# Semaphore starting credits for the gelu scratch tiles and the y0 accumulators in the layer-0 MLP loop, with the matching wait values

A Trainium2 kernel in raw Bass, reviewed for correctness before it was run.

## The reference

~~~python
import numpy as np
import jax
import jax.numpy as jnp
def _softmax(x, axis=-1):
    return jax.nn.softmax(x, axis=axis)
def _gelu(x):
    return jax.nn.gelu(x, approximate=True)
def _silu(x):
    return jax.nn.silu(x)
def _sigmoid(x):
    return jax.nn.sigmoid(x)
def _layernorm(x, axis=-1, eps=1e-05):
    m = jnp.mean(x, axis=axis, keepdims=True)
    v = jnp.var(x, axis=axis, keepdims=True)
    return (x - m) / jnp.sqrt(v + eps)
def _scatter_add(tgt, idx, src, axis=0):
    return tgt.at[idx].add(src)
def _segment_sum(src, seg, n):
    return jax.ops.segment_sum(src, seg, n)
kernel_name = 'mk_cond_seq_d4_seqx_r4_9f18e1'
def setup_inputs(seed: int=0):
    np.random.seed(seed)
    _w = jnp.asarray
    def _rec_inputs():
        import jax
        import jax.numpy as jnp
        _rk = jax.random.key(seed)
        x = 0.5 + 0.2887 * jax.random.normal(jax.random.fold_in(_rk, 1), (4, 512, 512), jnp.float32)
        _lenS = 512 - jax.random.randint(jax.random.fold_in(_rk, 7), (4,), 0, max(1, 512 // 4) + 1, jnp.int32)
        _lenS2 = 512 - jax.random.randint(jax.random.fold_in(_rk, 8), (4,), 0, max(1, 512 // 4) + 1, jnp.int32)
        itok_B_17_1546 = jax.random.randint(jax.random.fold_in(_rk, 12), (4,), 17, 1547, jnp.int32)
        itok_B_1_2 = jax.random.randint(jax.random.fold_in(_rk, 13), (4,), 1, 3, jnp.int32)
        return (x, itok_B_17_1546, itok_B_1_2, _lenS)
    x, itok_B_17_1546, itok_B_1_2, _lenS = _rec_inputs()
    def _L0_cond_setup():
        import jax, jax.numpy as jnp
        import numpy as np
        B, T, V = (8, 128, 512)
        H = 4 * V
        key = jax.random.key(seed)
        ks = jax.random.split(key, 16)
        s = lambda n: 1.0 / np.sqrt(n)
        inp = {'x': jax.random.uniform(ks[0], (B, T, V), dtype=jnp.float32), 'lens': jax.random.randint(ks[1], (B,), 1, T, dtype=jnp.int64), 'target_codes': jax.random.randint(ks[2], (B,), 0, V, dtype=jnp.int64), 'Wq': jax.random.normal(ks[3], (V, V), jnp.float32) * s(V), 'Wk': jax.random.normal(ks[4], (V, V), jnp.float32) * s(V), 'Wv': jax.random.normal(ks[5], (V, V), jnp.float32) * s(V), 'Wp': jax.random.normal(ks[6], (V, V), jnp.float32) * s(V), 'bp': jnp.zeros((V,), jnp.float32), 'cW1': jax.random.normal(ks[7], (V, H), jnp.float32) * s(V), 'cb1': jnp.zeros((H,), jnp.float32), 'cW2': jax.random.normal(ks[8], (H, V), jnp.float32) * s(H), 'cb2': jnp.zeros((V,), jnp.float32), 'mW1': jax.random.normal(ks[9], (2 * V, H), jnp.float32) * s(2 * V), 'mb1': jnp.zeros((H,), jnp.float32), 'mW2': jax.random.normal(ks[10], (H, V), jnp.float32) * s(H), 'mb2': jnp.zeros((V,), jnp.float32)}
        return inp
    _L0_cond_all = _L0_cond_setup()
    _L0_cond_in = {k: v for k, v in _L0_cond_all.items() if k in ('Wq', 'Wk', 'Wv', 'Wp', 'bp', 'cW1', 'cb1', 'cW2', 'cb2', 'mW1', 'mb1', 'mW2', 'mb2')}
    del _L0_cond_all
    def _L1_cond_setup():
        import jax, jax.numpy as jnp
        import numpy as np
        B, S, H = (8, 512, 512)
        BN = 256
        E = 3
        LN_EPS = 1e-05
        key = jax.random.key(seed)
        ks = jax.random.split(key, 8)
        stream = jax.random.randint(ks[0], (B,), 0, E, dtype=jnp.int32)
        hidden_states = jax.random.normal(ks[1], (B, S, H), dtype=jnp.float32)
        W_down = jax.random.normal(ks[2], (E, H, BN), dtype=jnp.float32) * 0.02
        b_down = jnp.zeros((E, BN), dtype=jnp.float32)
        W_up = jax.random.normal(ks[3], (E, BN, H), dtype=jnp.float32) * 0.02
        b_up = jnp.zeros((E, H), dtype=jnp.float32)
        ln_w = jnp.ones((E, H), dtype=jnp.float32)
        ln_b = jnp.zeros((E, H), dtype=jnp.float32)
        return {'stream': stream, 'hidden_states': hidden_states, 'W_down': W_down, 'b_down': b_down, 'W_up': W_up, 'b_up': b_up, 'ln_w': ln_w, 'ln_b': ln_b}
    _L1_cond_all = _L1_cond_setup()
    _L1_cond_in = {k: v for k, v in _L1_cond_all.items() if k in ('W_down', 'b_down', 'W_up', 'b_up', 'ln_w', 'ln_b')}
    del _L1_cond_all
    def _L2_cond_setup():
        import jax, jax.numpy as jnp
        import numpy as np
        H = 512
        K = 256
        R = 3
        B = 8
        S = 512
        LN_EPS = 1e-05
        key = jax.random.key(seed)
        ks = jax.random.split(key, 8)
        sd_d = 1.0 / np.sqrt(H)
        sd_u = 1.0 / np.sqrt(K)
        return {'role': jax.random.randint(ks[0], (B,), 0, R), 'hidden_states': jax.random.normal(ks[1], (B, S, H), dtype=jnp.float32), 'W_down': jax.random.uniform(ks[2], (R, H, K), jnp.float32, -sd_d, sd_d), 'b_down': jax.random.uniform(ks[3], (R, K), jnp.float32, -sd_d, sd_d), 'W_up': jax.random.uniform(ks[4], (R, K, H), jnp.float32, -sd_u, sd_u), 'b_up': jax.random.uniform(ks[5], (R, H), jnp.float32, -sd_u, sd_u), 'gamma': jnp.ones((R, H), jnp.float32), 'beta': jnp.zeros((R, H), jnp.float32)}
    _L2_cond_all = _L2_cond_setup()
    _L2_cond_in = {k: v for k, v in _L2_cond_all.items() if k in ('W_down', 'b_down', 'W_up', 'b_up', 'gamma', 'beta')}
    del _L2_cond_all
    def _L3_cond_setup():
        import jax, jax.numpy as jnp
        import numpy as np
        H = 512
        K = 256
        R = 3
        B = 8
        S = 512
        LN_EPS = 1e-05
        key = jax.random.key(seed)
        ks = jax.random.split(key, 8)
        sd_d = 1.0 / np.sqrt(H)
        sd_u = 1.0 / np.sqrt(K)
        return {'role': jax.random.randint(ks[0], (B,), 0, R), 'hidden_states': jax.random.normal(ks[1], (B, S, H), dtype=jnp.float32), 'W_down': jax.random.uniform(ks[2], (R, H, K), jnp.float32, -sd_d, sd_d), 'b_down': jax.random.uniform(ks[3], (R, K), jnp.float32, -sd_d, sd_d), 'W_up': jax.random.uniform(ks[4], (R, K, H), jnp.float32, -sd_u, sd_u), 'b_up': jax.random.uniform(ks[5], (R, H), jnp.float32, -sd_u, sd_u), 'gamma': jnp.ones((R, H), jnp.float32), 'beta': jnp.zeros((R, H), jnp.float32)}
    _L3_cond_all = _L3_cond_setup()
    _L3_cond_in = {k: v for k, v in _L3_cond_all.items() if k in ('W_down', 'b_down', 'W_up', 'b_up', 'gamma', 'beta')}
    del _L3_cond_all
    return {'x': x, 'itok_B_17_1546': itok_B_17_1546, 'itok_B_1_2': itok_B_1_2, '_lenS': _lenS, 'L0_cond_Wq': _L0_cond_in['Wq'], 'L0_cond_Wk': _L0_cond_in['Wk'], 'L0_cond_Wv': _L0_cond_in['Wv'], 'L0_cond_Wp': _L0_cond_in['Wp'], 'L0_cond_bp': _L0_cond_in['bp'], 'L0_cond_cW1': _L0_cond_in['cW1'], 'L0_cond_cb1': _L0_cond_in['cb1'], 'L0_cond_cW2': _L0_cond_in['cW2'], 'L0_cond_cb2': _L0_cond_in['cb2'], 'L0_cond_mW1': _L0_cond_in['mW1'], 'L0_cond_mb1': _L0_cond_in['mb1'], 'L0_cond_mW2': _L0_cond_in['mW2'], 'L0_cond_mb2': _L0_cond_in['mb2'], 'L1_cond_W_down': _L1_cond_in['W_down'], 'L1_cond_b_down': _L1_cond_in['b_down'], 'L1_cond_W_up': _L1_cond_in['W_up'], 'L1_cond_b_up': _L1_cond_in['b_up'], 'L1_cond_ln_w': _L1_cond_in['ln_w'], 'L1_cond_ln_b': _L1_cond_in['ln_b'], 'L2_cond_W_down': _L2_cond_in['W_down'], 'L2_cond_b_down': _L2_cond_in['b_down'], 'L2_cond_W_up': _L2_cond_in['W_up'], 'L2_cond_b_up': _L2_cond_in['b_up'], 'L2_cond_gamma': _L2_cond_in['gamma'], 'L2_cond_beta': _L2_cond_in['beta'], 'L3_cond_W_down': _L3_cond_in['W_down'], 'L3_cond_b_down': _L3_cond_in['b_down'], 'L3_cond_W_up': _L3_cond_in['W_up'], 'L3_cond_b_up': _L3_cond_in['b_up'], 'L3_cond_gamma': _L3_cond_in['gamma'], 'L3_cond_beta': _L3_cond_in['beta']}
def reference(x, itok_B_17_1546, itok_B_1_2, _lenS, L0_cond_Wq, L0_cond_Wk, L0_cond_Wv, L0_cond_Wp, L0_cond_bp, L0_cond_cW1, L0_cond_cb1, L0_cond_cW2, L0_cond_cb2, L0_cond_mW1, L0_cond_mb1, L0_cond_mW2, L0_cond_mb2, L1_cond_W_down, L1_cond_b_down, L1_cond_W_up, L1_cond_b_up, L1_cond_ln_w, L1_cond_ln_b, L2_cond_W_down, L2_cond_b_down, L2_cond_W_up, L2_cond_b_up, L2_cond_gamma, L2_cond_beta, L3_cond_W_down, L3_cond_b_down, L3_cond_W_up, L3_cond_b_up, L3_cond_gamma, L3_cond_beta):
    import jax
    import jax.numpy as jnp
    def _L0_cond_ref(x, lens, target_codes, Wq, Wk, Wv, Wp, bp, cW1, cb1, cW2, cb2, mW1, mb1, mW2, mb2):
        import jax, jax.numpy as jnp
        import numpy as np
        B, T, V = (8, 128, 512)
        H = 4 * V
        scale = V ** (-0.5)
        q = x @ Wq
        k = x @ Wk
        v = x @ Wv
        attn = jnp.einsum('btd,bTd->btT', q, k) * scale
        attn = jax.nn.softmax(attn, axis=-1)
        attn_out = jnp.einsum('btT,bTd->btd', attn, v) @ Wp + bp
        target_embed = jax.nn.one_hot(target_codes, V, dtype=x.dtype)[:, None, :]
        cms_out = jax.nn.gelu(attn_out @ cW1 + cb1, approximate=False) @ cW2 + cb2
        cms_out = cms_out + target_embed
        concat = jnp.concatenate([attn_out, cms_out], axis=-1)
        modifier = jax.nn.gelu(concat @ mW1 + mb1, approximate=False) @ mW2 + mb2
        out = jnp.clip(x + cms_out + modifier, 0.0, 1.0)
        return out
    def _L1_cond_ref(stream, hidden_states, W_down, b_down, W_up, b_up, ln_w, ln_b):
        import jax, jax.numpy as jnp
        import numpy as np
        B, S, H = (8, 512, 512)
        BN = 256
        E = 3
        LN_EPS = 1e-05
        Wd = W_down[stream]
        bd = b_down[stream]
        Wu = W_up[stream]
        bu = b_up[stream]
        g = ln_w[stream]
        b = ln_b[stream]
        residual = hidden_states
        h = jnp.einsum('bsh,bhk->bsk', hidden_states, Wd) + bd[:, None, :]
        h = jax.nn.gelu(h, approximate=False)
        h = jnp.einsum('bsk,bkh->bsh', h, Wu) + bu[:, None, :]
        h = residual + h
        mean = jnp.mean(h, axis=-1, keepdims=True)
        var = jnp.mean(jnp.square(h - mean), axis=-1, keepdims=True)
        h = (h - mean) * jax.lax.rsqrt(var + LN_EPS)
        return h * g[:, None, :] + b[:, None, :]
    def _L2_cond_ref(role, hidden_states, W_down, b_down, W_up, b_up, gamma, beta):
        import jax, jax.numpy as jnp
        import numpy as np
        H = 512
        K = 256
        R = 3
        B = 8
        S = 512
        LN_EPS = 1e-05
        h = jnp.einsum('bsh,bhk->bsk', hidden_states, W_down[role]) + b_down[role][:, None, :]
        h = jax.nn.gelu(h, approximate=False)
        u = jnp.einsum('bsk,bkh->bsh', h, W_up[role]) + b_up[role][:, None, :]
        y = hidden_states + u
        mean = jnp.mean(y, axis=-1, keepdims=True)
        var = jnp.mean(jnp.square(y - mean), axis=-1, keepdims=True)
        yn = (y - mean) * jax.lax.rsqrt(var + LN_EPS)
        return yn * gamma[role][:, None, :] + beta[role][:, None, :]
    def _L3_cond_ref(role, hidden_states, W_down, b_down, W_up, b_up, gamma, beta):
        import jax, jax.numpy as jnp
        import numpy as np
        H = 512
        K = 256
        R = 3
        B = 8
        S = 512
        LN_EPS = 1e-05
        h = jnp.einsum('bsh,bhk->bsk', hidden_states, W_down[role]) + b_down[role][:, None, :]
        h = jax.nn.gelu(h, approximate=False)
        u = jnp.einsum('bsk,bkh->bsh', h, W_up[role]) + b_up[role][:, None, :]
        y = hidden_states + u
        mean = jnp.mean(y, axis=-1, keepdims=True)
        var = jnp.mean(jnp.square(y - mean), axis=-1, keepdims=True)
        yn = (y - mean) * jax.lax.rsqrt(var + LN_EPS)
        return yn * gamma[role][:, None, :] + beta[role][:, None, :]
    x = _L0_cond_ref(x, _lenS, itok_B_17_1546, L0_cond_Wq, L0_cond_Wk, L0_cond_Wv, L0_cond_Wp, L0_cond_bp, L0_cond_cW1, L0_cond_cb1, L0_cond_cW2, L0_cond_cb2, L0_cond_mW1, L0_cond_mb1, L0_cond_mW2, L0_cond_mb2)
    x = _L1_cond_ref(itok_B_1_2, x, L1_cond_W_down, L1_cond_b_down, L1_cond_W_up, L1_cond_b_up, L1_cond_ln_w, L1_cond_ln_b)
    x = _L2_cond_ref(itok_B_1_2, x, L2_cond_W_down, L2_cond_b_down, L2_cond_W_up, L2_cond_b_up, L2_cond_gamma, L2_cond_beta)
    x = _L3_cond_ref(itok_B_1_2, x, L3_cond_W_down, L3_cond_b_down, L3_cond_W_up, L3_cond_b_up, L3_cond_gamma, L3_cond_beta)
    return x
_drawn_inputs = setup_inputs
def setup_inputs(seed=0):
    import zlib
    import numpy as np
    out = dict(_drawn_inputs(seed))
    spreads = {'L0_cond_bp': (0.0, 0.1),
     'L0_cond_cb1': (0.0, 0.1),
     'L0_cond_cb2': (0.0, 0.1),
     'L0_cond_mb1': (0.0, 0.1),
     'L0_cond_mb2': (0.0, 0.1),
     'L1_cond_b_down': (0.0, 0.1),
     'L1_cond_b_up': (0.0, 0.1),
     'L1_cond_ln_w': (1.0, 0.2),
     'L1_cond_ln_b': (0.0, 0.1),
     'L2_cond_gamma': (1.0, 0.2),
     'L2_cond_beta': (0.0, 0.1),
     'L3_cond_gamma': (1.0, 0.2),
     'L3_cond_beta': (0.0, 0.1)}
    factors = {'L0_cond_Wq': 8.0, 'L0_cond_Wk': 8.0, 'L2_cond_b_down': 7.194, 'L3_cond_b_down': 7.015}
    for name, (base, spread) in spreads.items():
        noise = np.random.default_rng([zlib.crc32(name.encode()), seed]).standard_normal(out[name].shape)
        drawn = base * np.exp(spread * noise) if base else spread * noise
        out[name] = jnp.asarray(drawn.astype(out[name].dtype))
    for name, factor in factors.items():
        out[name] = (out[name] * factor).astype(out[name].dtype)
    return out
~~~

## The kernel before

This version passed the check below.

Parts that the change does not touch are left out, as marked.

~~~python
from contextlib import ExitStack
import concourse.bass as bass
from concourse import mybir
F32 = mybir.dt.float32
F32R = mybir.dt.float32r
I32 = mybir.dt.int32
ALU = mybir.AluOpType
ACT = mybir.ActivationFunctionType
AX = mybir.AxisListType
P = 128
B = 4
S = 512
V = 512
H = 4 * V
KB = 256
LAYERS = 3
EXPERTS = 3
DT = V // P
MT = KB // P
HT = H // P
SCALE = V ** -0.5
EPS = 1e-5
W1 = DT * P + V
W2 = 2 * DT * P + V
NSLOT = 4
BANKS = 8
KiB = 1024
def build(nc, wts, xin, bias_in, codes_in, experts_in, mlp1, mlp2, wd_all, wu_all, pp_all, gb_all,
          bup_all, out):
    ctx = ExitStack()
    with ctx:
        base = -(-nc.sbuf_base // 64) * 64
        def at(name, kib, shape, dt=F32):
            return nc.alloc_sbuf_tensor_at(name, shape, dt, offset=base + int(kib * KiB))
        def sem(name):
            return ctx.enter_context(nc.semaphore(name))
# ... lines 37 to 69 left out
        NB_BIAS = 2 * HT + 3 * DT
# ... lines 71 to 92 left out
        psum = ctx.enter_context(nc.psum_tensor("psum", [P, BANKS, 512], F32))
        bank = [psum[:, i, :] for i in range(BANKS)]
        ACC = [bank[4 + d] for d in range(DT)]
        DOWN = [bank[0], bank[1]]
        UP = [bank[2 + i] for i in range(DT)]
        TR = [bank[6], bank[7]]
        ROWS = bank[0:DT]
        def f(ap):
            return ap.bitcast(F32)
        s_w = [sem(f"weight_{n}_landed") for n in ("v", "p", "q", "k")]
        s_x = sem("x_rows_landed")
# ... lines 104 to 107 left out
        s_cast = sem("codes_and_iota_cast")
        s_cbias = sem("cms_bias_ready")
        s_wp = sem("wp_hi_ready")
        s_wpl = sem("wp_split")
        bank_full = sem("bank_full")
        act_done = sem("act_done")
        dve_done = sem("dve_done")
        s_rmax = sem("row_max_found")
        s_nmax = sem("neg_row_max_ready")
        s_rinv = sem("row_sum_inverted")
        s_raw = [sem(f"raw_tile_landed_{i}") for i in range(NSLOT)]
        w_slot_free = sem("weight_slot_free")
        up_full = sem("up_bank_full")
        w_hi_done = sem("weight_hi_done")
        w_lo_done = sem("weight_lo_done")
        w_lo_pool = sem("weight_lo_done_pool")
        gelu_done = sem("gelu_done")
        g_hi_done = sem("g_hi_done")
        g_lo_done = sem("g_lo_done")
        s_acc1 = sem("cms_accumulated")
        s_acc2 = sem("modifier_accumulated")
        cms_hi_done = sem("cms_hi_done")
        cms_lo_done = sem("cms_lo_done")
        cms_added = sem("cms_added")
        mod_added = sem("modifier_added")
        y0_done = sem("y0_done")
        t_rawd = [sem(f"raw_down_landed_{i}") for i in range(2)]
        t_rawu = [sem(f"raw_up_landed_{i}") for i in range(2)]
        t_pp = [sem(f"unit_columns_landed_{i}") for i in range(B)]
        t_bc = [sem(f"unit_rows_landed_{i}") for i in range(2)]
        t_bup0 = sem("first_up_bias_landed")
        t_rows_full = sem("y0_rows_full")
        t_res_done = sem("y0_residual_done")
        t_yhi = sem("y_hi_done")
        t_ylo = sem("y_lo_done")
        t_yf = sem("y_scaled")
        t_down = sem("down_full")
        t_hf = sem("h_gelu_done")
        t_hhi = sem("h_hi_done")
        t_hlo = sem("h_lo_done")
        t_wdhi = sem("wd_hi_done")
        t_wdlo = sem("wd_lo_done")
        t_wuhi = sem("wu_hi_done")
        t_wulo = sem("wu_lo_done")
        t_up = sem("up_full")
        t_z = sem("z_summed")
        t_bn = sem("z_stats_taken")
        t_mv = sem("mean_var_ready")
        t_ve = sem("var_eps_ready")
        t_rstd = sem("rstd_ready")
        t_nmr = sem("shift_ready")
        t_zn = sem("z_normalised")
        t_tr = sem("transposed_full")
        t_bsum = sem("beta_sum_ready")
        t_rmul = sem("row_scaled")
        t_res = sem("row_result_ready")
        s_half = sem("minus_half_ready")
        s_ident0 = sem("identity_cleared")
        s_out = sem("output_stored")
        J_WV, J_WQ, J_WK, J_X0, J_VP, J_G, J_U0, J_V0, J_S0 = (4 * i for i in range(9))
        J_LOOP = 36
        JX, JPT, JU, JPV, JV, JS = (J_LOOP + 4 * i for i in range(6))
        PER = 24
        J_PT3 = J_LOOP + 3 * PER
        J_PV3 = J_PT3 + DT
        J_END = J_PV3 + DT
        SLOTS0 = NSLOT
        def w_ready(t, b, q=0):
            return 30 * b + 4 * q + t - 1
        block = ctx.enter_context(nc.Block())
        @block.sync
        def _(sp):
            for i in range(4):
                sp.dma_start(w_raw4[:, i, :, :], wts[i]).then_inc(s_w[i], 16)
            sp.dma_start(xrows[:, :, :], xin[0]).then_inc(s_x, 16)
            sp.dma_start(bias, bias_in).then_inc(s_small, 16)
            sp.dma_start(codes_i[:, :], codes_in.to_broadcast([P, B])).then_inc(s_small, 16)
            sp.dma_start(experts[:, :], experts_in).then_inc(s_idx, 16)
            sp.wait_ge(s_idx, 16)
            ex = [sp.value_load(experts[0:1, b:b + 1], min_val=0, max_val=EXPERTS - 1)
                  for b in range(B)]
            sp.wait_ge(bank_full, J_X0 + DT)
            sp.dma_start(xrows[:, :, :], xin[1]).then_inc(s_x, 16)
            with sp.Fori(0, 2) as b:
                sp.wait_ge(bank_full, b * PER + JX + DT)
                sp.dma_start(xrows[:, :, :], xin[bass.ds(b + 2, 1)].rearrange("o p k n -> p (o k) n")).then_inc(s_x, 16)
            sp.wait_ge(bank_full, J_PT3 + DT)
            with sp.Fori(0, B) as b:
                with sp.Fori(0, HT // NSLOT) as q:
                    for j in range(NSLOT):
                        if j == 2:
                            sp.wait_ge(bank_full, J_END)
                        sp.wait_ge(up_full, b * (2 * HT) + q * NSLOT + (j + 1))
                        sp.dma_start(raw[j][:, 0:W1], mlp1[bass.ds(q * NSLOT + j, 1)].rearrange("o p n -> (o p) n")).then_inc(s_raw[j], 16)
                with sp.Fori(0, HT // NSLOT) as q:
                    for j in range(NSLOT):
                        sp.wait_ge(up_full, b * (2 * HT) + q * NSLOT + (HT + j + 1))
                        sp.dma_start(raw[j][:, 0:W2], mlp2[bass.ds(q * NSLOT + j, 1)].rearrange("o p n -> (o p) n")).then_inc(s_raw[j], 16)
            def unit_loads(u, layer, b, first=False):
                row = layer * EXPERTS + ex[b]
                if not first:
                    sp.wait_ge(t_wdlo, u - 1)
                sp.dma_start(raw_d[b % 2][:, :, :], wd_all[bass.ds(row, 1)].rearrange("o p k n -> p (o k) n")).then_inc(t_rawd[b % 2], 16)
                if not first:
                    sp.wait_ge(t_wulo, u - 1)
                sp.dma_start(raw_u[b % 2][:, :, :], wu_all[bass.ds(row, 1)].rearrange("o p k n -> p (o k) n")).then_inc(t_rawu[b % 2], 16)
            def unit_columns(u, layer, b):
                if u >= B:
                    sp.wait_ge(t_yf, (u - 4) * DT + DT)
                row = layer * EXPERTS + ex[b]
                sp.dma_start(pp[:, b, :], pp_all[bass.ds(row, 1)].rearrange("o p n -> (o p) n")).then_inc(t_pp[b], 16)
            def unit_rows(u, layer, b):
                if u >= 2:
                    sp.wait_ge(t_res, (u - 2) * DT + DT)
                row = layer * EXPERTS + ex[b]
                sp.dma_start(bc[b % 2][:, 0:2, :], gb_all[bass.ds(row, 1)].to_broadcast([P, 2, V])).then_inc(t_bc[b % 2], 16)
                if layer < LAYERS - 1:
                    sp.dma_start(bc[b % 2][:, 2, :], bup_all[bass.ds(row + EXPERTS, 1)].to_broadcast([P, V])).then_inc(t_bc[b % 2], 16)
            TOT = 2 * HT * B
            sp.wait_ge(w_lo_done, 30 * B)
            sp.wait_ge(w_slot_free, SLOTS0 + TOT - 2)
            unit_loads(0, 0, 0, first=True)
            unit_loads(1, 0, 1, first=True)
            for b in range(B):
                sp.dma_start(bup0[:, b, :], bup_all[bass.ds(ex[b], 1)].to_broadcast([P, V])).then_inc(t_bup0, 16)
                unit_columns(b, 0, b)
            unit_rows(0, 0, 0)
            unit_loads(2, 0, 2)
            sp.wait_ge(w_slot_free, SLOTS0 + TOT)
            unit_rows(1, 0, 1)
            unit_loads(3, 0, 3)
            for u in range(4, 14):
                if u < 12:
                    unit_loads(u, u // B, u % B)
                    unit_columns(u, u // B, u % B)
# ... lines 243 to 247 left out
            sp.wait_ge(s_out, 16 * B * DT)
        @block.tensor
        def _(pe):
            def mm3(ps, lw, rw, first, last):
                nc.tensor.matmul(ps, lw(0), rw(0), start=first, stop=False)
                nc.tensor.matmul(ps, lw(0), rw(1), start=False, stop=False)
                return nc.tensor.matmul(ps, lw(1), rw(0), start=False, stop=last)
            def bank_wait(n):
                pe.wait_ge(dve_done, n - (BANKS - 1))
            def transposes(n, const, src, wait=None):
                for d in range(DT):
                    if const + d >= BANKS:
                        bank_wait(n + d)
                    for i in range(DT):
                        if wait and d == 0:
                            wait(i)
                        ins = nc.tensor.transpose(bank[(const + d) % BANKS][:, i * P:(i + 1) * P],
                                                  src[:, i, d * P:(d + 1) * P], ident[:, :])
                    ins.then_inc(bank_full, 1)
            def product(n, const, lhs, rhs, ready_l, ready_r):
                for m in range(DT):
                    bank_wait(n + m)
                    for k in range(DT):
                        if m == 0:
                            if ready_l is not None:
                                pe.wait_ge(dve_done, ready_l + (k + 1))
                            if ready_r is not None:
                                pe.wait_ge(dve_done, ready_r + (k + 1))
                        ins = mm3(bank[(const + m) % BANKS],
                                  lambda e: lhs[:, e, k, m * P:(m + 1) * P], lambda e: rhs[:, e, k, :],
                                  k == 0, k == DT - 1)
                    ins.then_inc(bank_full, 1)
            pe.wait_ge(s_ident, 1)
            pe.wait_ge(s_w[0], 16)
            transposes(J_WV, J_WV, w_raw4[:, 0, :, :])
            pe.wait_ge(s_w[2], 16)
            transposes(J_WQ, J_WQ, w_raw4[:, 2, :, :])
            pe.wait_ge(s_w[3], 16)
            transposes(J_WK, J_WK, w_raw4[:, 3, :, :])
            pe.wait_ge(s_x, 16)
            transposes(J_X0, J_X0, xrows[:, :, :])
            pe.wait_ge(s_wpl, 1)
            product(J_VP, J_VP, wvT, wp_s, J_WV, None)
            product(J_G, J_G, wqT, wkT, J_WQ, J_WK)
            product(J_U0, J_U0, g_w, xT, J_G, J_X0)
            product(J_V0, J_V0, xT, vp_w, None, J_VP)
            product(J_S0, J_S0, uT, xT, J_U0, None)
            with pe.Fori(0, B - 1) as b:
                n = b * PER
                pe.wait_ge(s_x, b * 16 + 32)
                transposes(n + JX, JX, xrows[:, :, :])
                pe.wait_ge(dve_done, n + JX)
                transposes(n + JPT, JPT, probs[:, :, :])
                product(n + JU, JU, g_w, xT, None, n + JX)
                product(n + JPV, JPV, v_n, pT, None, n + JPT)
                product(n + JV, JV, xT, vp_w, None, None)
                product(n + JS, JS, uT, xT, n + JU, None)
            pe.wait_ge(dve_done, J_PT3)
            for d in range(DT):
                bank_wait(J_PT3 + d)
                for i in range(DT):
                    ins = nc.tensor.transpose(bank[(J_PT3 + d) % BANKS][:, i * P:(i + 1) * P],
                                              probs[:, i, d * P:(d + 1) * P], ident[:, :])
                    if d == DT - 1 and i == 0:
                        ins.then_inc(w_slot_free, SLOTS0)
                    if d == DT - 1 and i == 1:
                        ins.then_inc(up_full, SLOTS0)
                ins.then_inc(bank_full, 1)
            product(J_PV3, J_PV3, v_n, pT, None, J_PT3)
            pe.wait_ge(dve_done, J_END)
            with pe.Fori(0, B) as b:
                def up_a(t, width, first, last):
                    s = t % NSLOT
                    for k in range(DT):
                        ins = mm3(bank[s], lambda e: w_hl[s][:, e, k * P:(k + 1) * P],
                                  lambda e: a_all[:, bass.ds(b, 1), e, k, :].rearrange("p o n -> p (o n)"),
                                  first and k == 0, last and k == DT - 1)
                    return ins
                def up_c(t, wait=False):
                    s = t % NSLOT
                    for k in range(DT):
                        if wait:
                            pe.wait_ge(cms_lo_done, b * DT + (k + 1))
                        ins = mm3(bank[s], lambda e: w_hl[s][:, e, (DT + k) * P:(DT + k + 1) * P],
                                  lambda e: cms[:, e, k, :], False, k == DT - 1)
                    return ins
                def down(t, q, off, first=False, last=False, done=None):
                    s = t % NSLOT
                    pe.wait_ge(g_lo_done, b * (2 * HT) + q * NSLOT + (t + 1))
                    for d in range(DT):
                        ins = mm3(ACC[d], lambda e: w_hl[s][:, e, off + d * P:off + (d + 1) * P],
                                  lambda e: g_hl[s][:, e, :], first, last)
                        if done is not None and d < DT - 1:
                            ins.then_inc(done, 1)
                        elif done is not None:
                            ins.then_inc(done, 1)
                    return ins
                def down_free(t, q, off, **kw):
                    down(t, q, off, **kw).then_inc(w_slot_free, 1)
                D1, D2 = DT * P, 2 * DT * P
                pe.wait_ge(w_lo_pool, b * 2 + 1)
                up_a(0, W1, True, True).then_inc(up_full, 1)
                pe.wait_ge(w_lo_pool, b * 2 + 2)
                up_a(1, W1, True, True).then_inc(up_full, 1)
                pe.wait_ge(w_lo_done, w_ready(2, b))
                up_a(2, W1, True, True).then_inc(up_full, 1)
                pe.wait_ge(y0_done, b * DT)
                down_free(0, 0, D1, first=True)
                pe.wait_ge(w_lo_done, w_ready(3, b))
                up_a(3, W1, True, True).then_inc(up_full, 1)
                down_free(1, 0, D1)
                with pe.Fori(0, HT // NSLOT - 1) as q:
                    for j in range(NSLOT):
                        pe.wait_ge(w_lo_done, w_ready(4 + j, b, q))
                        up_a(4 + j, W1, True, True).then_inc(up_full, 1)
                        down_free(2 + j, q, D1)
                pe.wait_ge(w_lo_done, w_ready(16, b))
                up_a(16, W2, True, False)
                down_free(14, 0, D1)
                pe.wait_ge(w_lo_done, w_ready(17, b))
                up_a(17, W2, True, False)
                down(15, 0, D1, last=True).then_inc(w_slot_free, 1)
                pe.wait_ge(w_lo_done, w_ready(18, b))
                up_a(18, W2, True, False)
                up_c(16, wait=True).then_inc(up_full, 1)
                up_c(17).then_inc(up_full, 1)
                up_c(18).then_inc(up_full, 1)
                pe.wait_ge(cms_added, (b + 1) * DT)
                down_free(16, 0, D2, first=True)
                pe.wait_ge(w_lo_done, w_ready(19, b))
                up_a(19, W2, True, False)
                up_c(19).then_inc(up_full, 1)
                down_free(17, 0, D2)
                with pe.Fori(0, HT // NSLOT - 1) as q:
                    for j in range(NSLOT):
                        pe.wait_ge(w_lo_done, w_ready(20 + j, b, q))
                        up_a(20 + j, W2, True, False)
                        up_c(20 + j).then_inc(up_full, 1)
                        down_free(18 + j, q, D2)
                down_free(30, 0, D2)
                down_free(31, 0, D2, last=True)
            for b in range(B):
                pe.wait_ge(y0_done, (b + 1) * DT)
                for i in range(DT):
                    if b:
                        pe.wait_ge(t_res_done, (b - 1) * DT + i + 1)
                    for d in range(DT):
                        ins = nc.tensor.transpose(ROWS[i][:, d * P:(d + 1) * P],
                                                  res[:, b, d, i * P:(i + 1) * P], ident[:, :])
                    ins.then_inc(t_rows_full, 1)
            def t_down_mm(u, b):
                pe.wait_ge(t_wdlo, u + 1)
                for m in range(MT):
                    if u > 0:
                        pe.wait_ge(t_hf, (u - 1) * MT + m + 1)
                    else:
                        pe.wait_ge(t_res_done, (B - 1) * DT + m + 1)
                    for k in range(DT):
                        if m == 0:
                            pe.wait_ge(t_ylo, u * DT + (k + 1))
                        ins = mm3(DOWN[m], lambda e: wd[b % 2][:, e, k, m * P:(m + 1) * P],
                                  lambda e: yT[b][:, e, k, :], k == 0, k == DT - 1)
                    ins.then_inc(t_down, 1)
            def t_up_mm(u, b):
                pe.wait_ge(t_wulo, u + 1)
                for i in range(DT):
                    if isinstance(u, int) and u == 0:
                        pe.wait_ge(t_res_done, B * DT)
                    else:
                        pe.wait_ge(t_z, u * DT - DT + i + 1)
                    for k in range(MT):
                        if i == 0:
                            pe.wait_ge(t_hlo, u * MT + (k + 1))
                        ins = mm3(UP[i], lambda e: h_hl[b % 2][:, e, k, i * P:(i + 1) * P],
                                  lambda e: wu[b % 2][:, e, k, :], k == 0, k == MT - 1)
                    ins.then_inc(t_up, 1)
            def t_transpose(u, b):
                for d in range(DT):
                    if isinstance(u, int) and u * DT + d < 2:
                        pass
                    else:
                        pe.wait_ge(t_yf, u * DT + (d - 1))
                    for i in range(DT):
                        if d == 0:
                            pe.wait_ge(t_zn, u * DT + (i + 1))
                        ins = nc.tensor.transpose(TR[d % 2][:, i * P:(i + 1) * P],
                                                  z[b % 2][:, i, d * P:(d + 1) * P], ident[:, :])
                    ins.then_inc(t_tr, 1)
            for s in range(13):
                if s < 12:
                    t_down_mm(s, s % B)
                if 1 <= s:
                    t_up_mm(s - 1, (s - 1) % B)
                if 2 <= s < 10:
                    t_transpose(s - 2, (s - 2) % B)
        @block.scalar
        def _(act):
            def hi_jobs(n, const, dst, keep=None, scale=None):
                for m in range(DT):
                    act.wait_ge(bank_full, n + (m + 1))
                    src = bank[(const + m) % BANKS]
                    if keep is not None:
                        nc.scalar.copy(keep(m), src)
                    if scale is None:
                        nc.scalar.copy(dst(m), src).then_inc(act_done, 1)
                    else:
                        nc.scalar.activation(dst(m), src, ACT.Identity, scale=scale).then_inc(act_done, 1)
            def exp_jobs(n, const):
                for m in range(DT):
                    act.wait_ge(s_nmax, n_s(n, m))
                    nc.scalar.activation(probs[:, m, :], bank[(const + m) % BANKS], ACT.Exp,
                                         bias=negmax[:, m:m + 1], accum_out=rowsum[:, m:m + 1]).then_inc(act_done, 1)
            def n_s(seq, m):
                return seq * DT + (m + 1)
            hi_jobs(J_WV, J_WV, lambda m: wvT[:, 0, m, :])
            act.wait_ge(s_w[1], 16)
            nc.scalar.copy(wp_s[:, 0, :, :], w_raw4[:, 1, :, :]).then_inc(s_wp, 1)
            hi_jobs(J_WQ, J_WQ, lambda m: wqT[:, 0, m, :])
            hi_jobs(J_WK, J_WK, lambda m: wkT[:, 0, m, :])
            hi_jobs(J_X0, J_X0, lambda m: xT[:, 0, m, :], keep=lambda m: res[:, 0, m, :])
            hi_jobs(J_VP, J_VP, lambda m: vp_w[:, 0, m, :])
            hi_jobs(J_G, J_G, lambda m: g_w[:, 0, m, :])
            hi_jobs(J_U0, J_U0, lambda m: uT[:, 0, m, :], scale=SCALE)
            hi_jobs(J_V0, J_V0, lambda m: v_n[:, 0, m, :])
            exp_jobs(0, J_S0)
            act.wait_ge(s_small, 32)
            def attn_jobs(n, const, b):
                for m in range(DT):
                    act.wait_ge(bank_full, n + (m + 1))
                    dst = (a_all[:, b, 0, m, :] if isinstance(b, int) else
                           a_all[:, bass.ds(b, 1), 0, m, :].rearrange("p o n -> p (o n)"))
                    nc.scalar.activation(dst, bank[(const + m) % BANKS], ACT.Identity,
                                         bias=bp[:, m:m + 1]).then_inc(act_done, 1)
            with act.Fori(0, B - 1) as b:
                n = b * PER
                hi_jobs(n + JX, JX, lambda m: xT[:, 0, m, :],
                        keep=lambda m: res[:, bass.ds(b + 1, 1), m, :].rearrange("p o n -> p (o n)"))
                hi_jobs(n + JPT, JPT, lambda m: pT[:, 0, m, :])
                hi_jobs(n + JU, JU, lambda m: uT[:, 0, m, :], scale=SCALE)
                attn_jobs(n + JPV, JPV, b)
                hi_jobs(n + JV, JV, lambda m: v_n[:, 0, m, :])
                exp_jobs(b + 1, JS)
            hi_jobs(J_PT3, J_PT3, lambda m: pT[:, 0, m, :])
            attn_jobs(J_PV3, J_PV3, B - 1)
            with act.Fori(0, B) as b:
                def gelu(t, q, bias_ap):
                    s = t % NSLOT
                    act.wait_ge(up_full, b * (2 * HT) + q * NSLOT + (SLOTS0 + t + 1))
                    act.wait_ge(g_lo_done, glo_before(t, q))
                    nc.scalar.activation(gf[t % 2][:, :], bank[s], ACT.Gelu, bias=bias_ap).then_inc(gelu_done, 1)
                    act.wait_ge(gelu_done, b * (2 * HT) + q * NSLOT + (t + 1))
                    nc.scalar.copy(g_hl[s][:, 0, :], gf[t % 2][:, :]).then_inc(g_hi_done, 1)
                def glo_before(t, q):
                    return b * (2 * HT) + q * NSLOT + max(t - 1, 0)
                def w_hi(t, q, width, n):
                    s = t % NSLOT
                    act.wait_ge(s_raw[s], (b * (2 * HT // NSLOT) + q + (n + 1)) * 16)
                    act.wait_ge(w_slot_free, b * (2 * HT) + q * NSLOT + (t + 1))
                    nc.scalar.copy(w_hl[s][:, 0, 0:width], raw[s][:, 0:width]).then_inc(w_hi_done, 1)
                w_hi(0, 0, W1, 0)
                w_hi(1, 0, W1, 0)
                with act.Fori(0, HT // NSLOT - 1) as q:
                    for j in range(NSLOT):
                        gelu(j, q, cb1[:, bass.ds(q * NSLOT + j, 1)])
                        w_hi(j + 2, q, W1, (j + 2) // NSLOT)
                for t in range(12, 16):
                    gelu(t, 0, cb1[:, t:t + 1])
                    w_hi(t + 2, 0, W1 if t + 2 < HT else W2, (t + 2) // NSLOT)
                w_hi(18, 0, W2, 4)
                for d in range(DT):
                    act.wait_ge(w_slot_free, b * (2 * HT) + (SLOTS0 + HT))
                    nc.scalar.activation(cms[:, 0, d, :], ACC[d], ACT.Identity,
                                         bias=cbias[:, bass.ds(b, 1), d]).then_inc(cms_hi_done, 1)
                with act.Fori(0, HT // NSLOT - 1) as q:
                    for j in range(NSLOT):
                        gelu(HT + j, q, mb1[:, bass.ds(q * NSLOT + j, 1)])
                        w_hi(HT + j + 3, q, W2, (HT + j + 3) // NSLOT)
                for t in range(28, 32):
                    gelu(t, 0, mb1[:, t - HT:t - HT + 1])
                    if t + 3 < 32:
                        w_hi(t + 3, 0, W2, (t + 3) // NSLOT)
            TOT = 2 * HT * B
            act.wait_ge(w_slot_free, SLOTS0 + TOT - 2)
            def wd_hi(u):
                act.wait_ge(t_rawd[u % 2], 16 * (u // 2 + 1))
                if u >= 2:
                    act.wait_ge(t_down, (u - 1) * MT)
                nc.scalar.copy(wd[u % 2][:, 0, :, :], raw_d[u % 2][:, :, :]).then_inc(t_wdhi, 1)
            def wu_hi(u):
                act.wait_ge(t_rawu[u % 2], 16 * (u // 2 + 1))
                if u >= 2:
                    act.wait_ge(t_up, (u - 1) * DT)
                nc.scalar.copy(wu[u % 2][:, 0, :, :], raw_u[u % 2][:, :, :]).then_inc(t_wuhi, 1)
            def y0_hi(b):
                act.wait_ge(y0_done, (b + 1) * DT)
                for d in range(DT):
                    nc.scalar.copy(yT[b][:, 0, d, :], res[:, b, d, :]).then_inc(t_yhi, 1)
            wd_hi(0)
            act.wait_ge(up_full, SLOTS0 + TOT)
            y0_hi(0)
            act.wait_ge(w_slot_free, SLOTS0 + TOT)
            wu_hi(0)
            for b in range(1, B):
                y0_hi(b)
            for s in range(14):
                if 2 <= s:
                    u = s - 2
                    for i in range(DT):
                        act.wait_ge(t_nmr, u + 1)
                        nc.scalar.activation(z[u % 2][:, i, :], z[u % 2][:, i, :], ACT.Identity,
                                             scale=rstd[:, u % 2, i:i + 1], bias=nmr[:, u % 2, i:i + 1]).then_inc(t_zn, 1)
                if s < 12:
                    for m in range(MT):
                        act.wait_ge(t_down, s * MT + m + 1)
                        if m == 0:
                            act.wait_ge(t_pp[s % B], 16 * (s // B + 1))
                        if s > 0:
                            act.wait_ge(t_hlo, (s - 1) * MT + m + 1)
                        nc.scalar.activation(hf[m][:, :], DOWN[m], ACT.Gelu, bias=pp[:, s % B, 8 + m:9 + m]).then_inc(t_hf, 1)
                        act.wait_ge(t_hf, s * MT + m + 1)
                        if s >= 2:
                            act.wait_ge(t_up, (s - 1) * DT)
                        nc.scalar.copy(h_hl[s % 2][:, 0, m, :], hf[m][:, :]).then_inc(t_hhi, 1)
                    if s + 1 < 12:
                        wd_hi(s + 1)
                    if s >= 1:
                        wu_hi(s)
                if 2 <= s < 10:
                    u = s - 2
                    for d in range(DT):
                        n = u * DT + d
                        act.wait_ge(t_tr, n + 1)
                        act.wait_ge(t_ylo, B * DT + n - 1)
                        nc.scalar.activation(yf[d % 2][:, :], TR[d % 2], ACT.Identity,
                                             scale=pp[:, u % B, d:d + 1], bias=pp[:, u % B, 4 + d:5 + d]).then_inc(t_yf, 1)
                        act.wait_ge(t_yf, n + 1)
                        nc.scalar.copy(yT[u % B][:, 0, d, :], yf[d % 2][:, :]).then_inc(t_yhi, 1)
        @block.vector
        def _(dve):
            def lo_jobs(n, const, tile, scale=None):
                for m in range(DT):
                    dve.wait_ge(act_done, n + (m + 1))
                    src = bank[(const + m) % BANKS]
                    if scale is None:
                        nc.vector.tensor_tensor(tile[:, 1, m, :], src, f(tile[:, 0, m, :]), ALU.subtract).then_inc(dve_done, 1)
                    else:
                        nc.vector.scalar_tensor_tensor(out=tile[:, 1, m, :], in0=src, scalar=scale, in1=f(tile[:, 0, m, :]),
                                                       op0=ALU.mult, op1=ALU.subtract).then_inc(dve_done, 1)
            def softmax_jobs(n, const, seq):
                for m in range(DT):
                    dve.wait_ge(bank_full, n + (m + 1))
                    nc.vector.reduce_max(rowmax[:, m:m + 1], bank[(const + m) % BANKS], AX.X).then_inc(s_rmax, 1)
                    dve.wait_ge(s_rmax, seq * DT + (m + 1))
                    nc.vector.tensor_scalar(negmax[:, m:m + 1], rowmax[:, m:m + 1], -1.0, None, ALU.mult).then_inc(s_nmax, 1)
                for m in range(DT):
                    dve.wait_ge(act_done, n + (m + 1))
                    nc.vector.reciprocal(rowinv[:, m:m + 1], rowsum[:, m:m + 1]).then_inc(s_rinv, 1)
                    dve.wait_ge(s_rinv, seq * DT + (m + 1))
                    nc.vector.tensor_scalar(probs[:, m, :], probs[:, m, :], rowinv[:, m:m + 1], None, ALU.mult).then_inc(dve_done, 1)
            def attn_lo(n, const, b):
                for m in range(DT):
                    dve.wait_ge(act_done, n + (m + 1))
# ... lines 610 to 642 left out
            with dve.Fori(0, B) as b:
                def seq_res(d):
                    return res[:, bass.ds(b, 1), d, :].rearrange("p o n -> p (o n)")
                def g_lo(t, q):
                    s = t % NSLOT
                    dve.wait_ge(g_hi_done, b * (2 * HT) + q * NSLOT + (t + 1))
                    nc.vector.tensor_tensor(g_hl[s][:, 1, :], gf[t % 2][:, :], f(g_hl[s][:, 0, :]), ALU.subtract).then_inc(g_lo_done, 1)
                def w_lo(t, q, width):
                    s = t % NSLOT
# ... lines 652 to 680 left out
                for d in range(DT):
                    dve.wait_ge(mod_added, b * DT + (d + 1))
                    nc.vector.tensor_scalar(seq_res(d), seq_res(d), 0.0, 1.0, ALU.max, ALU.min).then_inc(y0_done, 1)
            def wd_lo(u):
                dve.wait_ge(t_wdhi, u + 1)
# ... lines 686 to 706 left out
            for s in range(14):
# ... lines 708 to 720 left out
                if 1 <= s < 13:
                    u = s - 1
                    for i in range(DT):
# ... lines 724 to 732 left out
                        dve.wait_ge(t_bn, u * DT + i + 1)
                        if i == 0 and u >= 2:
                            dve.wait_ge(t_nmr, u - 1)
                        nc.vector.bn_aggr(mv[:, u % 2, i, :], stats[:, i, :]).then_inc(t_mv, 1)
# ... lines 737 to 743 left out
        def _(pool):
# ... lines 745 to 755 left out
            for u in range(12):
# ... lines 757 to 767 left out
                for i in range(DT):
                    pool.wait_ge(t_zn, u * DT + i + 1)
                    if i == 0 and u < 8:
                        pool.wait_ge(t_bsum, u + 1)
                    nc.gpsimd.tensor_tensor(res[:, u % B, i, :], z[i2][:, i, :], bc[i2][:, 0, :], ALU.mult).then_inc(t_rmul, 1)
                    pool.wait_ge(t_rmul, u * DT + i + 1)
                    nc.gpsimd.tensor_tensor(res[:, u % B, i, :], res[:, u % B, i, :], bc[i2][:, 3 if u < 8 else 1, :], ALU.add).then_inc(t_res, 1)
_OUT = "out_dram"
def kernel(**inputs):
# ... lines 777 to 780 left out
    def rows(w):
        return np.ascontiguousarray(w.reshape(-1, P, w.shape[-1]).transpose(1, 0, 2))
    def cols(v):
        return v.reshape(-1, P).T
    def up_tiles(w):
        k, t = w.shape[0] // P, w.shape[1] // P
        return w.reshape(k, P, t, P).transpose(2, 1, 0, 3).reshape(t, P, k * P)
    wts = np.stack([rows(a["L0_cond_" + n]) for n in ("Wv", "Wp", "Wq", "Wk")])
    mlp1 = np.concatenate([up_tiles(a["L0_cond_cW1"]), a["L0_cond_cW2"].reshape(HT, P, V)], axis=2)
# ... lines 790 to 809 left out
    args = [nc.dram_tensor(k, v.shape, mybir.dt.from_np(v.dtype), kind="ExternalInput").ap()
            for k, v in arrays.items()]
    args.append(nc.dram_tensor(_OUT, (B, P, DT, V), F32, kind="ExternalOutput").ap())
    build(nc, *args)
    r = run_bass_kernel_spmd(nc, [arrays], core_ids=[0])
    got = r.results[0][_OUT]
    return np.ascontiguousarray(got.transpose(0, 2, 1, 3)).reshape(B, S, V)
~~~

## The change

The change gives `g_lo_done` and `y0_done` a starting credit, posted by TensorE during the last `J_PT3` transposes in the way `w_slot_free` and `up_full` already receive theirs. Every wait on the two semaphores is raised by the same constant, `GF0` or `Y0`. The special case `max(t - 1, 0)` then disappears, and the gelu wait becomes one uniform expression that asks only for the release of the scratch tile it overwrites. The new ScalarE value `GF0 + t - 1` also equals the `t + 1` used by neighbouring waits.

~~~diff
--- before.py
+++ after.py
@@ -171,8 +171,10 @@
         J_PT3 = J_LOOP + 3 * PER
         J_PV3 = J_PT3 + DT
         J_END = J_PV3 + DT
         SLOTS0 = NSLOT
+        GF0 = 2
+        Y0 = DT
         def w_ready(t, b, q=0):
             return 30 * b + 4 * q + t - 1
         block = ctx.enter_context(nc.Block())
         @block.sync
@@ -311,8 +313,12 @@
                     if d == DT - 1 and i == 0:
                         ins.then_inc(w_slot_free, SLOTS0)
                     if d == DT - 1 and i == 1:
                         ins.then_inc(up_full, SLOTS0)
+                    if d == DT - 1 and i == 2:
+                        ins.then_inc(y0_done, Y0)
+                    if d == DT - 2 and i == 0:
+                        ins.then_inc(g_lo_done, GF0)
                 ins.then_inc(bank_full, 1)
             product(J_PV3, J_PV3, v_n, pT, None, J_PT3)
             pe.wait_ge(dve_done, J_END)
             with pe.Fori(0, B) as b:
@@ -332,9 +338,9 @@
                                   lambda e: cms[:, e, k, :], False, k == DT - 1)
                     return ins
                 def down(t, q, off, first=False, last=False, done=None):
                     s = t % NSLOT
-                    pe.wait_ge(g_lo_done, b * (2 * HT) + q * NSLOT + (t + 1))
+                    pe.wait_ge(g_lo_done, b * (2 * HT) + q * NSLOT + (GF0 + t + 1))
                     for d in range(DT):
                         ins = mm3(ACC[d], lambda e: w_hl[s][:, e, off + d * P:off + (d + 1) * P],
                                   lambda e: g_hl[s][:, e, :], first, last)
                         if done is not None and d < DT - 1:
@@ -350,9 +356,9 @@
                 pe.wait_ge(w_lo_pool, b * 2 + 2)
                 up_a(1, W1, True, True).then_inc(up_full, 1)
                 pe.wait_ge(w_lo_done, w_ready(2, b))
                 up_a(2, W1, True, True).then_inc(up_full, 1)
-                pe.wait_ge(y0_done, b * DT)
+                pe.wait_ge(y0_done, b * DT + Y0)
                 down_free(0, 0, D1, first=True)
                 pe.wait_ge(w_lo_done, w_ready(3, b))
                 up_a(3, W1, True, True).then_inc(up_full, 1)
                 down_free(1, 0, D1)
@@ -386,9 +392,9 @@
                         down_free(18 + j, q, D2)
                 down_free(30, 0, D2)
                 down_free(31, 0, D2, last=True)
             for b in range(B):
-                pe.wait_ge(y0_done, (b + 1) * DT)
+                pe.wait_ge(y0_done, Y0 + (b + 1) * DT)
                 for i in range(DT):
                     if b:
                         pe.wait_ge(t_res_done, (b - 1) * DT + i + 1)
                     for d in range(DT):
@@ -492,14 +498,12 @@
             with act.Fori(0, B) as b:
                 def gelu(t, q, bias_ap):
                     s = t % NSLOT
                     act.wait_ge(up_full, b * (2 * HT) + q * NSLOT + (SLOTS0 + t + 1))
-                    act.wait_ge(g_lo_done, glo_before(t, q))
+                    act.wait_ge(g_lo_done, b * (2 * HT) + q * NSLOT + (GF0 + t - 1))
                     nc.scalar.activation(gf[t % 2][:, :], bank[s], ACT.Gelu, bias=bias_ap).then_inc(gelu_done, 1)
                     act.wait_ge(gelu_done, b * (2 * HT) + q * NSLOT + (t + 1))
                     nc.scalar.copy(g_hl[s][:, 0, :], gf[t % 2][:, :]).then_inc(g_hi_done, 1)
-                def glo_before(t, q):
-                    return b * (2 * HT) + q * NSLOT + max(t - 1, 0)
                 def w_hi(t, q, width, n):
                     s = t % NSLOT
                     act.wait_ge(s_raw[s], (b * (2 * HT // NSLOT) + q + (n + 1)) * 16)
                     act.wait_ge(w_slot_free, b * (2 * HT) + q * NSLOT + (t + 1))
@@ -538,9 +542,9 @@
                 if u >= 2:
                     act.wait_ge(t_up, (u - 1) * DT)
                 nc.scalar.copy(wu[u % 2][:, 0, :, :], raw_u[u % 2][:, :, :]).then_inc(t_wuhi, 1)
             def y0_hi(b):
-                act.wait_ge(y0_done, (b + 1) * DT)
+                act.wait_ge(y0_done, Y0 + (b + 1) * DT)
                 for d in range(DT):
                     nc.scalar.copy(yT[b][:, 0, d, :], res[:, b, d, :]).then_inc(t_yhi, 1)
             wd_hi(0)
             act.wait_ge(up_full, SLOTS0 + TOT)
~~~

## The check

The check is the build for the chip, then a run in the instruction-level simulator with its race detector on. The run must end, and the outputs must be finite and agree with the reference within bounds. The ways it can end:

A. it passes
B. a data race: two accesses to the same memory (SBUF, PSUM or DRAM) that nothing orders, a PSUM bank conflict among them
C. a semaphore race: a wait that different increments can meet, or an increment or clear that is not ordered with a wait and can change what the wait sees
D. deadlock or hang: instructions wait on each other for ever, whether the build finds the cycle, the simulator stops, or the run times out
E. NaN or inf turns up in an output or on the way
F. wrong values: finite, but they differ from the reference by more than the check allows
G. a read of memory that was never written or still holds another tile's data, or an access out of bounds
H. the build refuses the kernel: no space, an operand or instruction that the hardware rules do not allow, or a check of the builder such as low-precision accumulation
I. the chip stops the program with an error

## The review, before the run

**Where the credits are posted.** The `J_PT3` block is plain Python code outside `pe.Fori`, so each credit is posted once. With DT = 4, `g_lo_done` gets +2 at (d=2, i=0) and `y0_done` gets +4 at (d=3, i=2). The existing credits sit at (3,0) and (3,1), and `bank_full` goes on i=3. No instruction carries two increments. An increment above 1 on a PE instruction is already used for `SLOTS0`.

**`y0_done` counts.** The total is 4 + 4·4 = 20.
- The loop wait `b * DT + Y0` asks for 4, 8, 12, 16. For b=0, PE's own credit meets it. For b≥1 it needs all four clips of the previous sequence, which protects ACC from `down_free(0, 0, D1, first=True)`.
- The tail wait `Y0 + (b + 1) * DT` on PE and in `y0_hi` asks for 8 to 20. Both were shifted, and the last equals the total.

**`g_lo_done` counts.** The total is 2 + 32·4 = 130.
- `down` waits for `GF0 + t + 1`, which is the old condition plus 2. The last is 96 + 2 + 32 = 130.
- `gelu` waits for `GF0 + t - 1`. For b=0 this is 1 at t=0 and 2 at t=1, both met by the credit. At t=2 it is 3, which needs `g_lo(0)`.

**Two engines on one semaphore.** This is new for the visible code and deserves most suspicion.
- For `g_lo_done`, the first VectorE increment needs `g_hi_done`. That follows gelu(0), which follows ScalarE's wait for ≥1. Before any VectorE increment only PE's +2 can meet that wait, so the two sources are ordered.
- For `y0_done`, PE waits for its own 4 before the first `down`. VectorE's clips follow `mod_added`, and so follow those matmuls.
- No VectorE increment can stand in for a missing credit.

**The weakened wait.** The old `max(t - 1, 0)` with j=0 gave 4q where 4q−1 suffices. It was one too strict at tiles 4 and 8, and at tile 0 of later sequences. The following hazards could have leaned on that surplus.
- `gf[t % 2]`: gelu(4) overwrites tile 2's data. It waits for 2+3=5, so `g_lo(0..2)` are done. The `g_hi` copy of tile 2 precedes `g_lo(2)` through `g_hi_done`.
- `g_hl[0]`: its reader `down(0)` precedes `up_a(4)` in PE order, and gelu(4) waits for that `up_full`.
- `bank[0]`: `up_a(4)` needs `w_lo` of tile 4. That needs `w_hi(4)`, whose `w_slot_free` wait for 5 means `down(0)` has finished, and so gelu(0) has too.
- `w_hi(t + 2)`: its own `w_slot_free` wait covers `down(t-2)`.
- Sequence boundary, b=1, t=0: the wait is 33, meaning 31 real completions, and `gf[0]` was last used by tile 30. The `up_full` wait also follows PE's `down(31)`, which had waited for all 32.

Second-phase calls use t ≥ 16 and t = 12..15 also exceeds 1, so the real conditions there are unchanged.

**Deadlock.** The credits are posted before PE enters the MLP loop, and none depends on a consumer. No wait exceeds its total.

**Data.** No shape, address, dtype or arithmetic changes, so numerics, bounds and initialisation stay as in the passing version.

**Least trusted place.** Some VectorE, GpSimd and sync lines are not visible. An unshifted wait on either semaphore there would fire early: `y0_done` by a whole sequence, `g_lo_done` by two tiles. The visible consumers of both are PE and ScalarE, and all are shifted. The visible VectorE users of these tiles wait on `g_hi_done` and `mod_added`, and the tail has its own `t_yhi` and `t_rows_full`.

Chances: A 90%, B 3%, C 4%, D 1%, E 0.3%, F 0.7%, G 0.3%, H 0.5%, I 0.2%.

Forecast: A

## The result

The version passed the check.

## Which parts matter

Each of these was run through the same check:

- the change without its part at lines 315 to 315 (from `ins.then_inc(bank_full, 1)`) of the kernel before: deadlocked ("DeadlockException: Deadlock detected! / simulate(): machine quiescent with 31 timeline(s) still parked — deadlock: /   core 0 I-1488: parked on DeviceAcquire { device: Engine { engine: PE, component: WAIT_STAGE }, role: OTHER, parts: DeviceParts { mask: 65535, mode: 0 } }")
- the change without its part at lines 336 to 354 (from `pe.wait_ge(g_lo_done, b * (2 * HT) + q * NSLOT + (t + 1))`) of the kernel before: failed with a data race ("RaceCondition: Single-core race (core 0) / READ(g_hl0_69) without proper synchronization with prior op WRITE(g_hl0_69) which is Activation instruction #190, but this READ is only synchronized with Activation instructions through #188. / Prior Instruction I-3585 : ACT TensorCopy wait:S[gelu_done]>=R[Activation_tmp_3574] out=[dt.float32r@g_hl0_69_set:[[1024, 128], [1, 512]]] in=[dt.float32@gf0_77_set:[[512, 128], [1, 512]]]  update:S[g_hi_done]++1")
- the change without its part at lines 390 to 390 (from `pe.wait_ge(y0_done, (b + 1) * DT)`) of the kernel before: passed the check

## Why

**What has to hold.** For a starting credit, check that it arrives before any wait that needs it, that every wait on the semaphore rises by the same amount, and that no later increment can be mistaken for it. TensorE posts +2 on `g_lo_done` and +4 on `y0_done` in the last `J_PT3` transposes, before `with pe.Fori(0, B) as b:`. Each is posted once.

**The posting is essential.** The run without it deadlocked, and the message shows an instruction parked on acquiring PE's wait stage.
- On TensorE, `pe.wait_ge(y0_done, b * DT + Y0)` stands before the first `down_free(0, 0, D1, first=True)`. With b=0 it asks for 4. The only other source of `y0_done` in the printed code is the VectorE clip at the end of the sequence body, behind `mod_added`.
- On ScalarE, gelu(0) waits for `GF0 + t - 1` = 1 on `g_lo_done` before it posts `g_hi_done`. VectorE's `g_lo` waits for `g_hi_done` before it posts `g_lo_done`.

Either wait alone would stop the kernel. The tool message names no semaphore, and the run removed both credits together, so it does not say which wait stopped the kernel first.

**The raised `down` wait in the loop is essential.** The run without lines 336 to 354 failed with a race on `g_hl0`. A read of it had no order after ScalarE's copy into it. The message does not name the reader, but VectorE's `g_lo` still waits on `g_hi_done`, which leaves TensorE's `down`. With the old wait, `down` asks for `t + 1`, which with the credit means t−1 real completions. Counting ScalarE's printed instructions as they execute, #188 is the last `cms` activation of the first sequence and #190 is the copy in gelu(16), so the read is that of `down_free(16, 0, D2, first=True)`. There the old wait of 17 is met once `g_lo(14)` is done. `GF0 + t + 1` = 19 needs the real `g_lo(16)`, and so the copy before it. For tiles 0 to 15 another order covers ScalarE's copy: `down` of tile t follows `up_a(t + 2)`, whose weights come from `w_hi(t + 2)`, and ScalarE issues that after gelu(t). From tile 16 on that lead is gone, because `w_hi(18)` stands before gelu(16). That run also reverted the `y0_done` wait in front of the first `down`, and the report concerns `g_hl0` only. What an unshifted `y0_done` wait there does by itself was not run.

**The raised tail wait on TensorE is not what decides.** The run without line 390 passed. Its old form asks for 4, 8, 12, 16, one sequence short.
- For sequences 0 to 2 the order is already there: the last trip of the loop waited for 3·4 + 4 = 16, which is the credit plus twelve clips.
- For sequence 3 the value 16 is stale, since the proper one is 20. The next wait in code is `pe.wait_ge(t_res_done, (b - 1) * DT + i + 1)`, which asks for 9 upward at b=3. If VectorE posts `t_res_done` after its clip loop, that closes the gap. The producer is in lines left out, so this is an inference.

The shift keeps the wait's stated meaning even though this check does not need it.

**The gelu wait.** `GF0 + t - 1` means t−1 real completions, so the last reader of `gf[t % 2]`, which is `g_lo(t - 2)`, is done. Tiles 0 and 1 of the first sequence pass on the credit alone, because nobody has used the scratch yet. The removed `max(t - 1, 0)` asked for one more at tiles 4 and 8 and at tile 0 of later sequences. That surplus was not needed: `g_hl[0]` and `bank[0]` are guarded by `up_full` and `w_slot_free`. Keeping the old expression with the credit would let that wait pass one or two completions early for t ≥ 2 in the first sequence. That was not run.

**Mixed sources.** Before any VectorE increment, ScalarE's wait for 1 on `g_lo_done` can be met only by TensorE. The first clip follows matmuls that come after TensorE's own wait for 4. Each credit is therefore ordered before the other engine's increments.

**Left open.** The shifts in `gelu` and `y0_hi` were not run alone.

## On a chip

The VectorE skill page ("VectorE: DVE Perf Modes") reports a trn2 fault in which high-rate on-completion semaphore increments from one engine can deadlock another. This kernel posts such increments densely from several engines, and nothing shown says whether the simulator models that fault.

## The review in hindsight

The forecast was right. The deciding step was "Before any VectorE increment only PE's +2 can meet that wait, so the two sources are ordered", together with the totals of 20 and 130. The runs agree with the counts: removing the posting deadlocks, and leaving TensorE's two loop waits unshifted races.

The tail received less scrutiny than the loop. "Both were shifted, and the last equals the total" checks the arithmetic but does not ask whether the TensorE tail wait still carries an ordering. The run without that shift passed. Two visible lines hinted at it. The loop's last `pe.wait_ge(y0_done, b * DT + Y0)` already demands 16, and `pe.wait_ge(t_res_done, (b - 1) * DT + i + 1)` follows in the tail. A wait that fires a whole sequence early need not be a fault when another wait stands behind it.

## What to carry to other kernels

When a semaphore gains a starting credit, list every wait on it and raise each by the credit. A consumer left behind can count the credit in place of real completions and read before the producer, as the `g_hl0` race shows. Check also that the credit is posted ahead of every raised wait, because without it this kernel deadlocked. A run that survives an unshifted wait shows only that the check does not depend on that wait, so look for the other wait that covers it.
